# A change to a kernel

A Trainium2 kernel in raw Bass. Each change is traced through the code before it is run; then its result is given, and at the end why.

## The inputs

From the reference program:

~~~python
kernel_name = 'mk_adaln_d1_jaxref_r4_270ce2'
~~~

The reference program's inputs, by name, type and shape:

~~~text
L0_attn_x: float32 [16, 512, 256]
L0_attn_Wq: float32 [256, 256]
L0_attn_bq: float32 [256]
L0_attn_Wk: float32 [256, 256]
L0_attn_bk: float32 [256]
L0_attn_Wv: float32 [256, 256]
L0_attn_bv: float32 [256]
L0_attn_Wpos: float32 [256, 256]
L0_attn_bpos: float32 [256]
L0_attn_Wo: float32 [256, 256]
L0_attn_bo: float32 [256]
L0_ffn_router_w: float32 [16, 256]
L0_ffn_router_b: float32 [16]
L0_ffn_w1: float32 [1024, 256]
L0_ffn_b1: float32 [1024]
L0_ffn_w2: float32 [256, 1024]
L0_ffn_b2: float32 [256]
L0_c: float32 [16, 256]
L0_wmod: float32 [256, 1536]
~~~

## The kernel

This version passes the check below. Parts that the changes do not touch are left out, as marked.

~~~python
import numpy as np
import concourse.bass as bass
from concourse import mybir
f32 = mybir.dt.float32
f16 = mybir.dt.float16
bf16 = mybir.dt.bfloat16
ALU = mybir.AluOpType
ACT = mybir.ActivationFunctionType
AX = mybir.AxisListType
P = 128
B, T, D, H = 16, 512, 256, 16
DH = D // H
F = 1024
NBLK, TOPK = 16, 4
KD = D // P
NT = T // P
FT = F // P
R, S = 8, 64
G, BG = 4, 4
EW = T + S - 1
RW = 2 * T
WS = 16.0
W2S = 64.0
SOFT = 1.0 / (WS * WS * DH ** 0.5)
# ... lines 25 to 34 stand in the diff
    def __init__(self, eng, sem, base=0):
        self.eng, self.sem, self.base, self.n = eng, sem, base, 0
    def __call__(self, ins):
        self.n += 1
        ins.then_inc(self.sem, 1)
        self.eng.wait_ge(self.sem, self.base + self.n)
        return ins
def load_positions(sp, scr, dst, h, done):
    for r in range(R):
# ... lines 44 to 49 stand in the diff
    stats = sb("stats", [P, 2, NT, 6], f32)
    mv = sb("mv", [P, 2, NT, 2], f32)
    vare = sb("vare", [P, 2, NT], f32)
    rstd = sb("rstd", [P, 2, NT], f32)
# ... lines 54 to 57 left out
    w_full = sb("w_full", [P, KD, 3 * D], f32)
    w_hi = sb("w_hi", [P, KD, 3 * D], f16)
    w_lo = sb("w_lo", [P, KD, 3 * D], f16)
    wpos = sb("wpos", [P, KD, D], f32)
    wpos_hi = sb("wpos_hi", [P, KD, D], f16)
    wpos_lo = sb("wpos_lo", [P, KD, D], f16)
# ... lines 64 to 82 left out
    c_in, small_in = sem("c_in"), sem("small_in1")
# ... lines 84 to 95 left out
    whi_ready = sem("whi_ready")
    wlo_ready = sem("wlo_ready")
    poslo_ready = sem("poslo_ready")
# ... lines 99 to 111 left out
    v_ready = sem("v_ready")
# ... lines 113 to 119 left out
    passage = sem("passage")
# ... lines 121 to 123 left out
    x4 = io["x"].rearrange("b (t p) d -> b p t d", p=P)
    def load_x(eng, b, par):
        eng.dma_start(x_in[:, par], x4[bass.ds(b, 1)].rearrange("o p t d -> p (o t) d"))\
            .then_inc(x_loaded[par], 16)
    def store_rows(eng, b, par, hl, m):
        src, hs = (qk_hi, qk_lo)[hl], slice(m * H // KD, (m + 1) * H // KD)
        eng.dma_start(scr["qk"][hl, hs, bass.ds(b, 1)].rearrange("h o d i -> h (o d) i"), src[:, par, m])\
            .then_inc(out_done[par], 16)
    by_scalar = ((0, 2), (0, 3))
    with nc.Block() as block:
        @block.sync
        def _(sp):
            def store_qk(b, par):
                one = bass.ds(b, 1)
                for m in range(2 * KD):
                    sp.wait_ge(qklo_ready, 2 * KD * b + m + 1)
                    for hl, src in enumerate((qk_hi, qk_lo)):
                        if m < KD:
                            sp.dma_start(scr["q_split"][hl, :, m * P:(m + 1) * P, one, :]
# ... lines 143 to 146 left out
            kp = lambda ap: ap.rearrange("(k p) n -> p k n", p=P)
            sp.dma_start(ident[:, :], io["ident"]).then_inc(small_in, 16)
            load_x(sp, 0, 0)
            for n, w in enumerate(("wq", "wk", "wv")):
                sp.dma_start(w_full[:, :, n * D:(n + 1) * D], kp(io[w])).then_inc(w_in, 16)
            with nc.allow_non_contiguous_dma(reason="biases, 256 elements each"):
                for n, w in enumerate(("bq", "bk", "bpos")):
                    sp.dma_start(bias[:, n], io[w].rearrange("(k p) -> p k", p=P)).then_inc(small_in, 16)
            load_x(sp, 1, 1)
            for n, w in enumerate(("bo", "b2")):
                sp.dma_start(bob2[:, n], io[w].rearrange("(a n) -> a n", a=1).to_broadcast([B, D]))\
                    .then_inc(gates_in, 16)
            sp.dma_start(keep["bv"][:, :], io["bv2"]).then_inc(gates_in, 16)
# ... lines 160 to 162 left out
            for hl, part in enumerate((e_hi, e_lo)):
                for k in range(KD):
                    dst = scr["e"][hl, k * H // KD:(k + 1) * H // KD]
                    sp.dma_start(dst.rearrange("h d y -> (h d) y"), part[:, k]).then_inc(e_stored, 16)
            sp.wait_ge(e_stored, 16 * 2 * KD)
            for hp in (0, 1):
                load_positions(sp, scr, keep["e_shift"][hp], hp, keep["e_in"][hp])
            sp.wait_ge(rows_ready, 1)
            sp.dma_start(scr["rows"], rows[:, :, :]).then_inc(misc_done, 16)
# ... lines 172 to 178 left out
        def _(act):
            kp = lambda ap: ap.rearrange("(k p) n -> p k n", p=P)
            act.dma_start(cT[:, :, :], kp(io["cT"])).then_inc(c_in, 16)
            for n in range(3):
                cols = slice(2 * n * D, 2 * (n + 1) * D)
                act.dma_start(wmod[:, :, cols], kp(io["wmod"])[:, :, cols]).then_inc(wmod_in[n], 16)
                if n == 0:
                    act.dma_start(wpos[:, :, :], kp(io["wpos"])).then_inc(pos_in, 16)
            act.dma_start(enc[:, :, :, :], io["enc"]).then_inc(pos_in, 16)
            act.wait_ge(c_in, 16)
            nc.scalar.activation(c_e[:, :, :], cT[:, :, :], ACT.Exp, scale=-1.0).then_inc(e_neg, 1)
            def norm_out(b, par):
                act.wait_ge(t_ready, b + 1)
                for k in range(KD):
                    last_ = nc.scalar.activation(h_full[:, par, k], t_ps[:, k], ACT.Identity,
                                                 bias=mods[:, KD * SA + k, bass.ds(b, 1)],
                                                 scale=mods[:, KD * CA + k, bass.ds(b, 1)])
                last_.then_inc(h_ready, 1)
            def qkv_out(i, par):
# ... lines 198 to 203 left out
                for j in range(2):
                    act.wait_ge(v_ready, 2 * b + j + 1)
                    nc.scalar.copy(v_all[:, bass.ds(NT * b + 2 * j, 2), :], v_ps[:, j]).then_inc(v_stored, 1)
# ... lines 207 to 211 left out
            nc.scalar.mul(wpos_hi[:, :, :], wpos[:, :, :], WS).then_inc(whi_ready, 1)
            act.wait_ge(w_in, 48)
            nc.scalar.mul(w_hi[:, :, :], w_full[:, :, :], WS).then_inc(whi_ready, 1)
# ... lines 215 to 217 left out
            for par in (0, 1):
                act.sem_inc(out_done[par], 16 * OUTS)
# ... lines 220 to 240 left out
        def _(pool):
# ... lines 242 to 246 left out
            def low(b, par):
                pool.wait_ge(hi_ready, b + 1)
                nc.gpsimd.tensor_tensor(h_lo[:, par], h_full[:, par], h_hi[:, par], ALU.subtract)\
# ... lines 250 to 255 left out
        def _(dve):
            own = Chain(dve, dve_own)
            def norm(i, par):
# ... lines 259 to 263 left out
                alone(dve, passage)
# ... lines 265 to 269 left out
                for t in range(NT):
                    last_ = nc.vector.tensor_scalar(xn[:, par, t], x_in[:, par, t], mv[:, par, t, 0:1],
                                                    rstd[:, par, t:t + 1], ALU.subtract, ALU.mult)
# ... lines 273 to 276 left out
            def qk_low(b, par):
                for m in range(2 * KD):
                    dve.wait_ge(qkhi_ready, 2 * KD * b + m + 1)
                    nc.vector.scalar_tensor_tensor(out=qk_lo[:, par, m], in0=qk_ps[:, m],
                                                   scalar=bias[:, m // KD, m % KD:m % KD + 1],
                                                   in1=qk_hi[:, par, m], op0=ALU.add, op1=ALU.subtract)\
                        .then_inc(qklo_ready, 1)
            dve.wait_ge(e_neg, 1)
            own(nc.vector.tensor_scalar(c_r[:, :, :], c_e[:, :, :], 1.0, None, ALU.add))
            own(nc.vector.reciprocal(c_e[:, :, :], c_r[:, :, :]))
            nc.vector.tensor_tensor(silu[:, :, :], cT[:, :, :], c_e[:, :, :], ALU.mult).then_inc(silu_ready, 1)
            norm(0, 0)
            dve.wait_ge(small_in, 16 * NSMALL)
            nc.vector.tensor_scalar(bias[:, :, :], bias[:, :, :], WS, None, ALU.mult).then_inc(bias_ready, 1)
            dve.wait_ge(bias_ready, 1)
            first = qk_ps[:, 3, 0:2 * KD * B].rearrange("p (m b) -> p m b", b=B)
            dve.wait_ge(mods_ps, 1)
            own(nc.vector.tensor_copy(mods[:, KD * SA:KD * SA + KD], first[:, KD * SA:KD * SA + KD]))
# ... lines 295 to 306 stand in the diff
            own(nc.vector.tensor_copy(mods[:, KD * GA:], v_ps[:, 1].rearrange("p a n -> p (a n)")[:, 0:4 * KD * B]
                                      .rearrange("p (m b) -> p m b", b=B)))
            nc.vector.tensor_copy(g_row[:, :, :], v_ps[0:B, 0]).then_inc(gates_out, 1)
            for n in range(2 * KD):
                dve.wait_ge(ehi_ready, n + 1)
                nc.vector.scalar_tensor_tensor(out=e_lo[:, n // 2, (n % 2) * T:(n % 2) * T + T], in0=qk_ps[:, n],
                                               scalar=bias[:, 2, n // 2:n // 2 + 1],
                                               in1=e_hi[:, n // 2, (n % 2) * T:(n % 2) * T + T],
                                               op0=ALU.add, op1=ALU.subtract).then_inc(elo_ready, 1)
            own(nc.vector.tensor_scalar(mods[:, KD * CB:KD * CB + KD], mods[:, KD * CB:KD * CB + KD],
                                        1.0, None, ALU.add))
            dve.wait_ge(gates_in, 48)
            own(nc.vector.tensor_scalar(g_sign[:, :, :], g_row[:, :, :], 0.0, 2.0, ALU.is_ge, ALU.mult))
            own(nc.vector.tensor_scalar(g_sign[:, :, :], g_sign[:, :, :], -1.0, None, ALU.add))
            own(nc.vector.tensor_tensor(g_row[:, :, :], g_row[:, :, :], g_sign[:, :, :], ALU.mult))
            own(nc.vector.tensor_scalar(g_row[:, :, :], g_row[:, :, :], 0.25, None, ALU.max))
            own(nc.vector.tensor_tensor(g_row[:, :, :], g_row[:, :, :], g_sign[:, :, :], ALU.mult))
            own(nc.vector.tensor_scalar(rows[:, 1], g_row[:, 0], 1.0 / WS, None, ALU.mult))
            own(nc.vector.tensor_tensor(rows[:, 0], g_row[:, 0], bob2[:, 0], ALU.mult))
            own(nc.vector.tensor_scalar(rows[:, 2], g_row[:, 1], 1.0 / W2S, None, ALU.mult))
            nc.vector.tensor_tensor(rows[:, 3], g_row[:, 1], bob2[:, 1], ALU.mult).then_inc(rows_ready, 1)
# ... lines 328 to 337 left out
        def _(pe):
# ... lines 339 to 345 left out
            def qkv(b, par, first=False):
                pe.wait_ge(lo_ready, b + 1)
                parts = [(hi, w) for hi, w in ((h_hi, w_hi), (h_lo, w_hi), (h_hi, w_lo))]
# ... lines 349 to 360 left out
                for t in range(NT):
# ... lines 362 to 369 left out
                    if t % 2:
                        last_.then_inc(v_ready, 1)
# ... lines 372 to 380 left out
            pe.wait_ge(small_in, 16 * NSMALL)
# ... lines 382 to 391 left out
            pe.wait_ge(poslo_ready, 1)
            for n in range(2 * KD):
# ... lines 394 to 396 left out
                for k in range(KD):
                    for w, e in ((wpos_hi, 0), (wpos_lo, 0), (wpos_hi, 1)):
# ... lines 399 to 403 left out
            pe.wait_ge(wlo_ready, 1)
# ... lines 405 to 421 left out
def attend(nc, io, scr, keep, sb, pb, sem):
    v_all, ident = keep["v_all"], keep["ident"]
    NS = 4
    CH = 16
    NCH = S // CH
    q_rep = [sb(f"q_rep{i}", [P, G, T], f16) for i in (0, 1)]
    q_shift = [sb(f"q_shift{i}", [P, 2, B, S], f16) for i in (0, 1)]
    k_rep = [sb(f"k_rep{i}", [P, 2, G, T], f16) for i in (0, 1)]
# ... lines 430 to 432 left out
    stat_k = sb("stat_k", [P, NS, G, BG, R], f16)
    stat_e = sb("stat_e", [P, NS, 2, B, R], f16)
    neg_max = sb("neg_max", [P, NS], f32)
    shift = sb("shift", [P, NS], f32)
    probs = sb("probs", [P, NS, T], f32)
# ... lines 438 to 443 stand in the diff
    masks_in = sem("masks_in")
    head_in = [sem("head_in0"), sem("head_in1")]
    stat_ready = sem("stat_ready")
# ... lines 447 to 450 left out
    t_ready = [sem("t_ready0"), sem("t_ready1")]
    t_out = [sem("t_out0"), sem("t_out1")]
    v_ready = sem("v_ready2")
# ... lines 454 to 459 stand in the diff
    LAST = H * NCH
    SET = 3
    with nc.Block() as block:
        @block.sync
        def _(sp):
            sp.dma_start(mask_b[:, :, :], io["mask_b"]).then_inc(masks_in, 16)
            sp.dma_start(mask_r[:, :], io["mask_r"]).then_inc(masks_in, 16)
            def load_head(h, hp):
                rows = bass.ds(h * DH, DH)
                def inc(dst, src):
                    sp.dma_start(dst, src).then_inc(head_in[hp], 16)
                one = bass.ds(h, 1)
                half = BG * DH
                for hl in (0, 1):
                    inc(q_shift[hp][:, hl],
                        scr["q_split"][hl, :, rows, :, :].rearrange("r d b s -> r d (b s)"))
                    inc(q_rep[hp][half * hl:half * hl + half],
                        scr["qk"][hl, one].rearrange("o (g b) d i -> (o b d) g i", g=G))
                    for twice in (0, 1):
                        inc(k_rep[hp][half * twice:half * twice + half, hl],
                            scr["qk"][hl, bass.ds(h + H, 1)].rearrange("o (g b) d i -> (o b d) g i", g=G))
            def store_out(h):
# ... lines 482 to 487 stand in the diff
                for hp in (0, 1):
# ... lines 489 to 505 stand in the diff
                pool.wait_ge(s_ready, n + 1)
                q = q_rep[hp].rearrange("p g (r s) -> p g r s", r=R)[:, :, :, bass.ds(step, 1)]
                q = q.rearrange("p g r s -> p g (r s)").unsqueeze(2).to_broadcast([P, G, BG, R])
                m = mask_b[:, :, :].unsqueeze(1).to_broadcast([P, G, BG, R])
                nc.gpsimd.tensor_tensor(stat_k[:, u], q, m, ALU.mult).then_inc(stat_ready, 1)
                q = q_shift[hp][:, :, :, bass.ds(step, 1)].rearrange("p l b s -> p (l b) s")
                m = mask_r[:, :].unsqueeze(1).to_broadcast([P, 2 * B, R])
                nc.gpsimd.tensor_tensor(stat_e[:, u].rearrange("p l b r -> p (l b) r"),
                                        q.to_broadcast([P, 2 * B, R]), m, ALU.mult).then_inc(stat_ready, 1)
            with pool.Fori(0, H // 2) as hh:
                for hp in (0, 1):
                    pool.wait_ge(head_in[hp], 16 * LOADS * (hh + 1))
                    alone(pool, passage_pool)
                    with pool.Fori(0, S // NS) as k:
                        for u in range(NS):
                            stage(hh, hp, NS * k + u, hh * (2 * S) + (S * hp + u) + k * NS, u)
        @block.scalar
        def _(act):
            act.sem_inc(exp_done, NS)
            act.sem_inc(t_out[0], HC)
            act.sem_inc(o_ready, 1)
            def exp(n, u):
                act.wait_ge(shift_ready, n + 1)
                nc.scalar.activation(probs[:, u], s_ps[:, u], ACT.Exp, bias=shift[:, u:u + 1], scale=SOFT)\
                    .then_inc(exp_done, 1)
            def out_even(m, cp, q):
                act.wait_ge(t_ready[0], m + 1)
                nc.scalar.copy(probs_t[cp][:, :, :, bass.ds(q, 1)].rearrange("p j c q -> p j (c q)"),
                               t_ps[:, 0].rearrange("p (j c) -> p j c", j=NT)).then_inc(t_out[0], 1)
            def out_pv(step, at):
                act.wait_ge(pv_done, step + 1)
                nc.scalar.copy(o_acc[:, :, :, bass.ds(at, CH)],
                               o_ps[:, :, :].rearrange("p g (r s) -> p g r s", r=R)).then_inc(o_ready, 1)
            with act.Fori(0, H // 2) as hh:
                for hp in (0, 1):
                    with act.Fori(0, NCH // 2) as cc:
                        for cp in (0, 1):
                            chunk = hh * (2 * NCH) + (NCH * hp + cp) + cc * 2
# ... lines 544 to 552 left out
                            if cp:
                                act.wait_ge(o_stored, 16 * G * (hh * 2 + hp + 1))
                                out_pv(chunk, cc * (2 * CH))
                            else:
                                out_pv(chunk, (NCH - 1) * CH - cc * (2 * CH))
            act.wait_ge(o_stored, 16 * G * H)
            out_pv(LAST, (NCH - 1) * CH)
        @block.vector
        def _(dve):
            dve.sem_inc(t_out[1], HC)
            nc.vector.memset(v_head[:, :, :], WS).then_inc(v_ready, 1)
            def row_max(n, u):
# ... lines 565 to 568 left out
                nc.vector.tensor_scalar(shift[:, u:u + 1], neg_max[:, u:u + 1], SOFT, None, ALU.mult)\
                    .then_inc(shift_ready, 1)
            def out_odd(m, cp, q):
                dve.wait_ge(t_ready[1], m + 1)
                nc.vector.tensor_copy(probs_t[cp][:, :, :, bass.ds(q, 1)].rearrange("p j c q -> p j (c q)"),
                                      t_ps[:, 1].rearrange("p (j c) -> p j c", j=NT)).then_inc(t_out[1], 1)
            with dve.Fori(0, H // 2) as hh:
                for hp in (0, 1):
                    with dve.Fori(0, NCH // 2) as cc:
                        for cp in (0, 1):
                            chunk = hh * (2 * NCH) + (NCH * hp + cp) + cc * 2
                            if cp:
                                dve.wait_ge(pv_done, chunk)
                                nc.vector.tensor_copy(v_head[:, :, 0:DH],
                                                      v_all[:, :, bass.ds((hh * 2 + hp) * DH, DH)])\
                                    .then_inc(v_ready, 1)
# ... lines 585 to 588 left out
                            with dve.Fori(1, CH // NS) as k:
                                n, m = chunk * CH + k * NS, chunk * HC + k * 2
                                row_max(n, 0)
                                out_odd(m - 1, cp, NS * k - 1)
                                for u in range(1, NS):
# ... lines 594 to 599 stand in the diff
                pe.wait_ge(exp_done, n + 1)
                pe.wait_ge(stat_ready, n * 2 + 2)
                for i, (ql, el) in enumerate(((0, 0), (1, 0), (0, 1))):
                    nc.tensor.matmul(s_ps[:, u], stat_e[:, u, ql], e_shift[hp][:, el, bass.ds(at, T)],
                                     start=(i == 0), stop=False, skip_group_check=True)
                for kl in (0, 1):
                    for g in range(G):
                        last_ = nc.tensor.matmul(s_ps[32 * g:32 * g + 32, u], stat_k[:, u, g], k_rep[hp][:, kl, g],
# ... lines 608 to 617 left out
            def values(step, buf, copies):
                for par in (0, 1):
                    pe.wait_ge(t_out[par], step * HC + HC)
                pe.wait_ge(v_ready, copies)
                pe.wait_ge(o_ready, step + 1)
                for g in range(G):
                    for j in range(NT):
                        for b in range(BG):
                            bb = g * BG + b
                            last_ = nc.tensor.matmul(o_ps[32 * b:32 * b + 32, g], v_head[:, bb * NT + j],
                                                     probs_t[buf][:, j, bb * R:(bb + 1) * R, :],
                                                     start=(j == 0), stop=(j == NT - 1), skip_group_check=True)
                last_.then_inc(pv_done, 1)
            with pe.Fori(0, H // 2) as hh:
                for hp in (0, 1):
                    pe.wait_ge(head_in[hp], 16 * LOADS * (hh + 1))
                    pe.wait_ge(e_in[hp], 16 * R * (hh + 1))
                    alone(pe, passage_pe)
                    with pe.Fori(0, NCH // 2) as cc:
                        for cp in (0, 1):
                            chunk = hh * (2 * NCH) + (NCH * hp + cp) + cc * 2
                            at = cc * (-2 * CH) + (S - 1 - CH * cp)
                            def steps(k):
                                n, m = chunk * CH + k * NS, chunk * HC + k * 2
                                scores(hp, n, at + k * -NS, 0)
                                if k > 0:
                                    turn(n - 1, m - 1, 3)
                                scores(hp, n + 1, at + k * -NS - 1, 1)
                                scores(hp, n + 2, at + k * -NS - 2, 2)
                                turn(n, m, 0)
                                scores(hp, n + 3, at + k * -NS - 3, 3)
# ... lines 649 to 652 left out
                            values(chunk, 1 - cp, hh * NCH + (hp * (NCH // 2) + SET + cp) + cc)
                            turn(chunk * CH + (CH - 1), chunk * HC + (HC - 1), 3)
            values(LAST, 1, LAST // 2 + SET)
def ffn(nc, io, scr, keep, sb, pb, sem, out):
    mods, ident, bv = keep["mods"], keep["ident"], keep["bv"]
    NR = 8
    wo_full = sb("wo_full", [P, KD, D], f32)
    w1_full = sb("w1_full", [P, KD, F], f32)
    w2_full = sb("w2_full", [P, FT, D], f32)
    wo_hi, wo_lo = sb("wo_hi", [P, KD, D], f16), sb("wo_lo", [P, KD, D], f16)
    w1_hi, w1_lo = sb("w1_hi", [P, KD, F], f16), sb("w1_lo", [P, KD, F], f16)
    w2_hi, w2_lo = sb("w2_hi", [P, FT, D], f16), sb("w2_lo", [P, FT, D], f16)
    wr_full = sb("wr_full", [P, KD, NBLK], f32)
    wr_hi, wr_lo = sb("wr_hi", [P, KD, NBLK], f16), sb("wr_lo", [P, KD, NBLK], f16)
    b1 = sb("b1", [P, FT], f32)
    rb = sb("rb", [P, NBLK], f32)
# ... lines 669 to 675 stand in the diff
    ga_bo = sb("ga_bo", [P, 2, D], f32)
    gates = sb("gates", [P, 2, 3, D], f32)
    o_hi, o_lo = sb("o_hi", [P, KD, T], f16), sb("o_lo", [P, KD, T], f16)
# ... lines 679 to 700 left out
    y = sb("y", [P, 2, NT, D], f32)
    a_ps = pb("a_ps", [P, 2 * T], f32)
    l_ps = pb("l_ps", [P, NT, NBLK], f32)
# ... lines 704 to 714 stand in the diff
    y_out = [sem("f_y_out0"), sem("f_y_out1")]
    rlo_ready = [sem("f_rlo_ready0"), sem("f_rlo_ready1")]
    NB_IN = 6
    NOWN = 17
    last = B - 1
    with nc.Block() as block:
        @block.sync
# ... lines 722 to 738 stand in the diff
            def load_ahead(b, par):
# ... lines 740 to 760 stand in the diff
                    store(bb * 2 + par, par)
                    load_gates(bb * 2 + par + 2, par)
            for par in (0, 1):
                store(B - 2 + par, par)
            for par in (0, 1):
                sp.wait_ge(y_out[par], 16 * (B // 2) + 16)
        @block.scalar
        def _(act):
# ... lines 769 to 783 stand in the diff
                    last_ = nc.scalar.activation(o_hi[:, k], pv[:, par, k], ACT.Identity, bias=bv[:, k:k + 1])
                last_.then_inc(s["ohi_ready"], 1)
            def norm_out(b):
                act.wait_ge(s["t_ready"], b + 1)
                for k in range(KD):
                    last_ = nc.scalar.activation(h_full[:, k], a_ps[:, k * T:(k + 1) * T], ACT.Identity,
                                                 bias=mods[:, KD * SB + k, bass.ds(b, 1)],
                                                 scale=mods[:, KD * CB + k, bass.ds(b, 1)])
                last_.then_inc(s["h_ready"], 1)
            def router_exp(b):
                act.wait_ge(s["le_in"], b + 1)
                nc.scalar.activation(lg[:, 1], lg[:, 0], ACT.Exp).then_inc(s["le_out"], 1)
# ... lines 796 to 798 left out
            def relus(b, ms):
                for m in ms:
                    act.wait_ge(s["r_ready"], b * FT + m + 1)
                    act.wait_ge(rlo_ready[m % 2], (b + 1) * (FT // 2))
                    nc.scalar.activation(r_full[:, m % NR], r_ps[:, m % 2], ACT.Relu, bias=b1[:, m:m + 1],
                                         scale=1.0 / WS).then_inc(s["relu_ready"], 1)
                    nc.scalar.activation(r_hi[:, m], r_ps[:, m % 2], ACT.Relu, bias=b1[:, m:m + 1],
                                         scale=1.0 / WS).then_inc(s["relu_ready"], 1)
# ... lines 807 to 818 stand in the diff
            with act.Fori(0, B // 2 - 1) as bb:
                for par in (0, 1):
                    body(bb * 2 + par, par)
# ... lines 822 to 824 left out
        def _(pool):
            nc.gpsimd.memset(half[:, :], -0.5).then_inc(s["half_set"], 1)
            pool.sem_inc(rlo_ready[0], FT // 2)
            pool.wait_ge(s["half_set"], 1)
            def add_bo(b, par, i):
                pool.wait_ge(b_in[par], 16 * NB_IN * (i + 1))
                nc.gpsimd.tensor_tensor(x_bo[:, :, :], x_in[:, par],
                                        ga_bo[:, par].unsqueeze(1).to_broadcast([P, NT, D]), ALU.add)\
# ... lines 833 to 836 left out
            def add_b2(b, par):
                nc.gpsimd.tensor_tensor(x2_b2[:, par], x2[:, :, :],
                                        gates[:, par, 2].unsqueeze(1).to_broadcast([P, NT, D]), ALU.add)\
                    .then_inc(s["xb2_ready"], 1)
            def relu_low(b, ms):
                for m in ms:
                    pool.wait_ge(s["relu_ready"], b * (2 * FT) + 2 * m + 2)
                    nc.gpsimd.tensor_tensor(r_lo[:, m], r_full[:, m % NR], r_hi[:, m], ALU.subtract)\
# ... lines 845 to 857 left out
                for par in (0, 1):
                    body(bb * 2 + par, par, bb)
            body(B - 2, 0, 0, ahead=False)
# ... lines 861 to 878 stand in the diff
                dve.wait_ge(s["ohi_ready"], b + 1)
                for k in range(KD):
                    last_ = nc.vector.scalar_tensor_tensor(out=o_lo[:, k], in0=pv[:, par, k], scalar=bv[:, k:k + 1],
                                                           in1=o_hi[:, k], op0=ALU.add, op1=ALU.subtract)
                last_.then_inc(s["olo_ready"], 1)
            def residual_norm(b, par, i):
                own = Chain(dve, s["own"], base=b * NOWN)
                dve.wait_ge(g_in[par], 16 * (i + 1))
                dve.wait_ge(s["wo_ready"], b + 1)
                own(nc.vector.tensor_tensor(x2[:, :, :], a_ps[:, :].rearrange("p (t d) -> p t d", t=NT),
                                            gates[:, par, 0].unsqueeze(1).to_broadcast([P, NT, D]), ALU.mult))
                dve.wait_ge(s["xbo_ready"], b + 1)
                own(nc.vector.tensor_tensor(x2[:, :, :], x2[:, :, :], x_bo[:, :, :], ALU.add))
# ... lines 892 to 894 left out
                alone(dve, s["passage"])
# ... lines 896 to 900 left out
                for t in range(NT):
                    last_ = nc.vector.tensor_scalar(xn[:, t], x2[:, t], mv[:, t, 0:1], rstd[:, t:t + 1],
                                                    ALU.subtract, ALU.mult)
                last_.then_inc(s["xn_ready"], 1)
                return own
            def high(b):
# ... lines 907 to 909 left out
                nc.vector.tensor_tensor(h_lo[:, :, :], h_full[:, :, :], h_hi[:, :, :], ALU.subtract)\
                    .then_inc(s["lo_ready"], 1)
            def choose(b, own):
                wide = lambda ap: ap.unsqueeze(2).to_broadcast([P, NT, NBLK])
                z, e, p = lg[:, 0], lg[:, 1], lg[:, 2]
                dve.wait_ge(s["lg_ready"], b + 1)
                own(nc.vector.scalar_tensor_tensor(out=p, in0=l_ps[:, :, :], scalar=1.0 / WS,
                                                   in1=rb[:, :].unsqueeze(1).to_broadcast([P, NT, NBLK]),
                                                   op0=ALU.mult, op1=ALU.add))
                own(nc.vector.tensor_reduce(red[:, 0], p, AX.X, ALU.max))
                nc.vector.tensor_tensor(z, p, wide(red[:, 0]), ALU.subtract).then_inc(s["le_in"], 1)
                dve.wait_ge(s["le_out"], b + 1)
                own(nc.vector.tensor_reduce(red[:, 1], e, AX.X, ALU.add))
                own(nc.vector.reciprocal(red[:, 2], red[:, 1]))
                own(nc.vector.tensor_tensor(p, e, wide(red[:, 2]), ALU.mult))
                alone(dve, s["passage"])
                for t in range(NT):
                    nc.vector.max(top8[:, t], p[:, t]).then_inc(s["max_ready"], 1)
                dve.wait_ge(s["max_ready"], NT * (b + 1))
                least = top8[:, :, TOPK - 1:TOPK].to_broadcast([P, NT, NBLK])
                own(nc.vector.tensor_tensor(above[:, :, :], p, least, ALU.is_gt))
                own(nc.vector.tensor_tensor(ties[:, :, NBLK:], p, least, ALU.is_equal))
                own(nc.vector.tensor_reduce(red[:, 3], above[:, :, :], AX.X, ALU.add))
                src, dst = ties, run_a
                for d in (1, 2, 4, 8):
                    own(nc.vector.tensor_tensor(dst[:, :, NBLK:], src[:, :, NBLK:], src[:, :, NBLK - d:2 * NBLK - d],
                                                ALU.add))
                    src, dst = dst, run_b if dst is run_a else run_a
                own(nc.vector.tensor_tensor(keep_m[:, :, :], src[:, :, NBLK:], wide(red[:, 3]), ALU.add))
                own(nc.vector.scalar_tensor_tensor(out=keep_m[:, :, :], in0=keep_m[:, :, :], scalar=TOPK + 0.5,
                                                   in1=ties[:, :, NBLK:], op0=ALU.is_le, op1=ALU.mult))
                own(nc.vector.tensor_tensor(keep_m[:, :, :], keep_m[:, :, :], above[:, :, :], ALU.add))
                assert own.n == NOWN, own.n
                nc.vector.tensor_scalar(off[:, :, :], keep_m[:, :, :], -1.0, OFF, ALU.add, ALU.mult)\
                    .then_inc(s["off_ready"], 1)
            def relu_low(b, ms):
                for m in ms:
                    dve.wait_ge(s["relu_ready"], b * (2 * FT) + 2 * m + 2)
                    nc.vector.tensor_tensor(r_lo[:, m], r_full[:, m % NR], r_hi[:, m], ALU.subtract)\
                        .then_inc(rlo_ready[1], 1)
            def finish(b, par, i):
                dve.wait_ge(y_out[par], 16 * (i + 1))
                dve.wait_ge(s["f_ready"], b + 1)
                nc.vector.tensor_tensor(y[:, par], f_ps[:, :, :],
                                        gates[:, par, 1].unsqueeze(1).to_broadcast([P, NT, D]), ALU.mult)\
                    .then_inc(s["scaled"], 1)
                dve.wait_ge(s["scaled"], b + 1)
                dve.wait_ge(s["xb2_ready"], b + 1)
                nc.vector.tensor_tensor(y[:, par], y[:, par], x2_b2[:, par], ALU.add).then_inc(s["y_ready"], 1)
            def body(b, par, i, i_next, ahead=True):
                dve.wait_ge(s["xb2_ready"], b + 1)
# ... lines 961 to 982 stand in the diff
            body(B - 2, 0, B // 2 - 1, B // 2 - 1, ahead=False)
            relu_low(last, (1, 3, 5, 7))
            finish(last, 1, B // 2 - 1)
        @block.tensor
        def _(pe):
            def parts(a_hi, a_lo, b_hi, b_lo):
                return (a_hi, b_hi), (a_lo, b_hi), (a_hi, b_lo)
            def project_out(b):
                pe.wait_ge(s["olo_ready"], b + 1)
                for t in range(NT):
                    n = 0
                    for k in range(KD):
                        for o, w in parts(o_hi, o_lo, wo_hi, wo_lo):
# ... lines 996 to 1006 left out
            def logits(b):
                pe.wait_ge(s["lo_ready"], b + 1)
                for t in range(NT):
                    n = 0
                    for k in range(KD):
                        for h, w in parts(h_hi, h_lo, wr_hi, wr_lo):
# ... lines 1013 to 1021 left out
            def hidden(b, ms, first=False):
                for m in ms:
                    if not (first and m < 2):
                        pe.wait_ge(s["relu_ready"], b * (2 * FT) + 2 * m - 2)
                    cols = slice(m * P, (m + 1) * P)
                    n = 0
                    for k in range(KD):
                        for w, h in ((w1_hi, h_hi), (w1_hi, h_lo), (w1_lo, h_hi)):
# ... lines 1030 to 1035 left out
            def down(b, ts):
                for t in ts:
                    n = 0
                    for k in range(FT):
                        if t == 0:
                            pe.wait_ge(rlo_ready[k % 2], b * (FT // 2) + (k // 2 + 1 + FT // 2))
                        for r, w in parts(r_hi, r_lo, w2_hi, w2_lo):
# ... lines 1043 to 1045 left out
                if NT - 1 in ts:
                    last_.then_inc(s["f_ready"], 1)
            def body(b, first=False):
# ... lines 1049 to 1051 left out
                turn(b + 1)
                if not first:
                    pe.wait_ge(s["y_ready"], b)
# ... lines 1055 to 1066 stand in the diff
                for par in (0, 1):
                    body(bb * 2 + par)
            body(B - 2)
            turn_mask(last)
            hidden(last, range(0, FT))
            pe.wait_ge(s["y_ready"], last)
            down(last, range(0, NT))
def program(nc, io, out):
    scr = {
        "qk": nc.dram_tensor("qk_scratch", [2, 2 * H, B, DH, T], f16, kind="Internal").ap(),
# ... lines 1077 to 1083 stand in the diff
    def tools(ctx):
        return (lambda n, sh, dt: ctx.enter_context(nc.sbuf_tensor(n, sh, dt)),
                lambda n, sh, dt: ctx.enter_context(nc.psum_tensor(n, sh, dt)),
                lambda n: ctx.enter_context(nc.semaphore(n)))
    with ExitStack() as whole:
        sb = tools(whole)[0]
# ... lines 1090 to 1096 left out
        with ExitStack() as values:
            keep["v_all"] = tools(values)[0]("v_all", [P, B * NT, D], f32)
            for part in (project, attend):
                with ExitStack() as ctx:
                    part(nc, io, scr, keep, *tools(ctx))
        with ExitStack() as ctx:
            ffn(nc, io, scr, keep, *tools(ctx), out)
def kernel(**inputs):
# ... lines 1105 to 1117 left out
    mask_b = np.zeros((2, BG, DH, BG, R), np.float16)
    for b in range(BG):
        mask_b[:, b, :, b, :] = 1
    mask_r = np.zeros((R, DH, R), np.float16)
# ... lines 1122 to 1126 left out
    arrays = {
        "x": a["x"], "cT": a["c"].T, "wmod": a["wmod"], "ident": np.eye(P, dtype=np.float32),
        "wq": a["Wq"], "wk": a["Wk"], "wv": a["Wv"], "wpos": a["Wpos"], "enc": encT,
        "bq": a["bq"], "bk": a["bk"], "bpos": a["bpos"], "bo": a["bo"], "b2": a["b2"],
        "bv2": a["bv"].reshape(KD, P).T, "wo": a["Wo"], "rwT": a["router_w"].T, "rb": a["router_b"],
        "w1T": a["w1"].T, "b1_2": a["b1"].reshape(FT, P).T, "w2T": a["w2"].T,
# ... lines 1133 to 1137 left out
    io = {k: nc.dram_tensor("in_" + k, v.shape, mybir.dt.from_np(v.dtype), kind="ExternalInput").ap()
          for k, v in arrays.items()}
    out = nc.dram_tensor("out_x", (B, T, D), f32, kind="ExternalOutput").ap()
    program(nc, io, out)
    r = run_bass_kernel_spmd(nc, [{"in_" + k: v for k, v in arrays.items()}], core_ids=[0])
    return r.results[0]["out_x"]
~~~

## The check

Each version is built for the chip and then run in the instruction-level simulator with its race detector on. The run must end, and the outputs must be finite and agree with the reference within bounds. A version can fail by a data race, a semaphore race, a deadlock, NaN or inf, wrong values, a read of memory that it has not written, or a refusal by the build. The simulator fills memory that was never written with NaN and refuses most reads of bytes that still belong to an earlier tile.

## Change 1, to the kernel above

~~~diff
--- before.py
+++ after.py
@@ -25,10 +25,8 @@
 EPS = 1e-5
 OFF = float(2 ** 60)
 SA, CA, GA, SB, CB, GB = range(6)
-def split_weight(dve, chain, hi, lo, full, scale):
-    chain(dve.tensor_scalar(full, full, scale, None, ALU.mult))
-    chain(dve.tensor_copy(hi, full))
-    return chain(dve.tensor_tensor(lo, full, hi, ALU.subtract))
+def low_part(dve, lo, hi, full, scale):
+    return dve.scalar_tensor_tensor(out=lo, in0=full, scalar=scale, in1=hi, op0=ALU.mult, op1=ALU.subtract)
 def alone(eng, passage):
     eng.sem_inc(passage, 1)
 class Chain:
@@ -44,6 +42,10 @@
         at = T - S - S * r
         sp.dma_start(dst[r * DH:(r + 1) * DH, :, 0:EW],
                      scr["e"][:, bass.ds(h, 1), :, at:at + EW].rearrange("l o d y -> (o d) l y")).then_inc(done, 16)
+def spread_sums(sp, scr, name, h, sums, store):
+    a = scr["o"][bass.ds(h, 1), DH] if name == "o" else scr["inv"][bass.ds(h, 1)]
+    a = a.rearrange("o b (c i) -> (o b c) i", i=B * T // P)
+    return sp.dma_start(a, sums[:, :]) if store else sp.dma_start(sums[:, :], a)
 def project(nc, io, scr, keep, sb, pb, sem):
     v_all, mods, ident = keep["v_all"], keep["mods"], keep["ident"]
     x_in = sb("x_in", [P, 2, NT, D], f32)
@@ -295,12 +297,9 @@
             nc.vector.tensor_scalar(mods[:, KD * CA:KD * CA + KD], first[:, KD * CA:KD * CA + KD],
                                     1.0, None, ALU.add).then_inc(mods_ready, 1)
             dve.wait_ge(whi_ready, 1)
-            nc.vector.scalar_tensor_tensor(out=wpos_lo[:, :, :], in0=wpos[:, :, :], scalar=WS,
-                                           in1=wpos_hi[:, :, :], op0=ALU.mult, op1=ALU.subtract)\
-                .then_inc(poslo_ready, 1)
+            low_part(nc.vector, wpos_lo[:, :, :], wpos_hi[:, :, :], wpos[:, :, :], WS).then_inc(poslo_ready, 1)
             dve.wait_ge(whi_ready, 2)
-            nc.vector.scalar_tensor_tensor(out=w_lo[:, :, :], in0=w_full[:, :, :], scalar=WS, in1=w_hi[:, :, :],
-                                           op0=ALU.mult, op1=ALU.subtract).then_inc(wlo_ready, 1)
+            low_part(nc.vector, w_lo[:, :, :], w_hi[:, :, :], w_full[:, :, :], WS).then_inc(wlo_ready, 1)
             high(0, 0)
             norm(0, 1)
             dve.wait_ge(mods_ps, 2)
@@ -438,6 +437,7 @@
     probs_t = [sb(f"probs_t{i}", [P, NT, B * R, CH], f32) for i in (0, 1)]
     v_head = sb("v_head", [P, B * NT, 2 * DH], f32)
     o_acc = sb("o_acc", [P, G, R, S], f32)
+    head_sums = sb("head_sums", [P, B * T // P], f32)
     s_ps = pb("s_ps", [P, NS, T], f32)
     t_ps = pb("t_ps2", [P, 2, T], f32)
     o_ps = pb("o_ps", [P, G, P], f32)
@@ -454,6 +454,7 @@
     pv_done = sem("pv_done")
     o_ready = sem("o_ready")
     o_stored = sem("o_stored")
+    sums_in, inv_ready, inv_stored = sem("sums_in"), sem("inv_ready"), sem("inv_stored")
     passage_pe, passage_pool = sem("passage_pe"), sem("passage_pool")
     LOADS = 8
     HC = CH // 2
@@ -482,6 +483,13 @@
                 for g in range(G):
                     dst = scr["o"][bass.ds(h, 1), :, g * BG:(g + 1) * BG, :].rearrange("o m b i -> b (o m) i")
                     sp.dma_start(dst, o_acc[:, g]).then_inc(o_stored, 16)
+            def load_sums(h):
+                sp.wait_ge(o_stored, 16 * G * (h + 1))
+                spread_sums(sp, scr, "o", h, head_sums, False).then_inc(sums_in, 16)
+            def store_inv(h):
+                sp.wait_ge(inv_ready, h + 1)
+                spread_sums(sp, scr, "inv", h, head_sums, True).then_inc(inv_stored, 16)
+            sp.sem_inc(inv_stored, 16)
             load_head(0, 0)
             load_head(1, 1)
             with sp.Fori(0, H // 2 - 1) as hh:
@@ -489,17 +497,26 @@
                     h = 2 * hh + hp
                     sp.wait_ge(o_ready, NCH * h + 2)
                     store_out(h)
+                    sp.wait_ge(inv_stored, 16 * h + 16)
+                    load_sums(h)
                     sp.wait_ge(s_ready, S * (h + 1) + NS)
                     load_head(h + 2, hp)
                     load_positions(sp, scr, e_shift[hp], h + 2, e_in[hp])
-            for h in (H - 2, H - 1, H):
+                    store_inv(h)
+            for h in (H - 2, H - 1):
                 sp.wait_ge(o_ready, NCH * h + 2)
                 store_out(h)
+                sp.wait_ge(inv_stored, 16 * h + 16)
+                load_sums(h)
+                store_inv(h)
+            sp.wait_ge(o_ready, NCH * H + 2)
+            store_out(H)
+            sp.wait_ge(inv_stored, 16 * H + 16)
             sp.wait_ge(o_stored, 16 * G * (H + 1))
         @block.gpsimd
         def _(pool):
             nc.gpsimd.memset(probs_t[1][:, :, :, :], 0.0).then_inc(v_ready, 1)
-            nc.gpsimd.memset(o_acc[:, :, :, :], 0.0).then_inc(v_ready, 1)
+            nc.gpsimd.memset(o_acc[:, :, :, :], 1.0).then_inc(v_ready, 1)
             pool.sem_inc(s_ready, NS)
             pool.wait_ge(masks_in, 32)
             def stage(hh, hp, step, n, u):
@@ -594,6 +611,8 @@
                                     row_max(n + u, u)
                                 out_odd(m, cp, NS * k + 1)
                             out_odd(chunk * HC + (HC - 1), cp, CH - 1)
+                    dve.wait_ge(sums_in, 16 * (hh * 2 + hp + 1))
+                    nc.vector.reciprocal(head_sums[:, :], head_sums[:, :]).then_inc(inv_ready, 1)
         @block.tensor
         def _(pe):
             def scores(hp, n, at, u):
@@ -669,7 +688,7 @@
     ident_b = sb("ident_b", [P, P], bf16)
     spread = sb("spread", [NBLK, F], bf16)
     half = sb("half3", [P, NT], f32)
-    sums = sb("sums", [P, B * T * H // P], f32)
+    sums = sb("sums", [P, B * T // P], f32)
     x_in = sb("x_in3", [P, 2, NT, D], f32)
     pv = sb("pv", [P, 2, KD, T], f32)
     inv = sb("inv", [P, 2, KD, T], f32)
@@ -704,11 +723,11 @@
     m_ps = pb("m_ps", [NBLK, T], bf16)
     r_ps = pb("r_ps", [P, 2, T], f32)
     f_ps = pb("f_ps", [P, NT, D], f32)
-    names = ("sums_in", "sums_out", "inv_ready", "w_in0", "w_in1", "w_in2", "w_in3", "small_in", "w_split", "own",
+    names = ("sums_in", "sums_out", "inv_ready", "w_in0", "w_in1", "w_in2", "small_in", "w_split", "whi_ready", "own",
              "half_set", "pv_scaled", "ohi_ready", "olo_ready", "xbo_ready", "wo_ready", "x2_ready", "stats_ready", "aggr_ready", "max_ready",
              "vare_ready", "rstd_ready", "xb2_ready", "xn_ready", "t_ready", "h_ready", "hi_ready", "lo_ready",
              "lg_ready", "le_in", "le_out", "off_ready", "offt_ps", "offt_ready", "r_ready", "relu_ready",
-             "f_ready", "y_ready", "setup_own", "passage", "scaled")
+             "f_ready", "y_ready", "zeros_set", "passage", "scaled")
     s = {n: sem("f_" + n) for n in names}
     b_in = [sem("f_b_in0"), sem("f_b_in1")]
     g_in = [sem("f_g_in0"), sem("f_g_in1")]
@@ -722,17 +741,20 @@
         def _(sp):
             x4 = io["x"].rearrange("b (t p) d -> b p t d", p=P)
             out4 = out.rearrange("b (t p) d -> b p t d", p=P)
+            def halves(k):
+                return slice(1 + k * H // KD, 1 + (k + 1) * H // KD)
+            def load_inv(b, par):
+                for k in range(KD):
+                    sp.dma_start(inv[:, par, k], scr["inv"][halves(k), bass.ds(b, 1), :]
+                                 .to_broadcast([H // KD, DH, T])).then_inc(b_in[par], 16)
             def load(b, par):
                 def inc(dst, src):
                     sp.dma_start(dst, src).then_inc(b_in[par], 16)
                 one = bass.ds(b, 1)
+                for k in range(KD):
+                    inc(pv[:, par, k], scr["o"][halves(k), 0:DH, one, :].rearrange("h d o i -> h d (o i)"))
                 inc(x_in[:, par], x4[one].rearrange("o p t d -> p (o t) d"))
                 inc(ga_bo[:, par], scr["rows"][one, 0, :].to_broadcast([P, D]))
-                for k in range(KD):
-                    hs = slice(1 + k * H // KD, 1 + (k + 1) * H // KD)
-                    inc(pv[:, par, k], scr["o"][hs, 0:DH, one, :].rearrange("h d o i -> h d (o i)"))
-                    hs = slice(k * H // KD, (k + 1) * H // KD)
-                    inc(inv[:, par, k], scr["inv"][hs, one, :].to_broadcast([H // KD, DH, T]))
             def load_gates(b, par):
                 sp.dma_start(gates[:, par], scr["rows"][bass.ds(b, 1), 1:4, :].to_broadcast([P, 3, D]))\
                     .then_inc(g_in[par], 16)
@@ -740,21 +762,21 @@
                 sp.wait_ge(s["olo_ready"], b + 1)
                 sp.wait_ge(s["xbo_ready"], b + 1)
                 load(b + 2, par)
+                load_inv(b + 2, par)
             def store(b, par):
                 sp.wait_ge(s["y_ready"], b + 1)
                 sp.dma_start(out4[bass.ds(b, 1)].rearrange("o p t d -> p (o t) d"), y[:, par])\
                     .then_inc(y_out[par], 16)
-            sp.dma_start(sums[:, :],
-                         scr["o"][1:, DH, :, :].rearrange("h (b c) i -> h b (c i)", b=P // H))\
-                .then_inc(s["sums_in"], 16)
+            spread_sums(sp, scr, "o", H, sums, False).then_inc(s["sums_in"], 16)
+            load(0, 0)
             sp.wait_ge(s["inv_ready"], 1)
-            sp.dma_start(scr["inv"].rearrange("h (b c) i -> h b (c i)", b=P // H),
-                         sums[:, :]).then_inc(s["sums_out"], 16)
+            spread_sums(sp, scr, "inv", H, sums, True).then_inc(s["sums_out"], 16)
             sp.wait_ge(s["sums_out"], 16)
-            load(0, 0)
-            for par in (0, 1):
-                load_gates(par, par)
+            load_inv(0, 0)
+            load_gates(0, 0)
             load(1, 1)
+            load_inv(1, 1)
+            load_gates(1, 1)
             with sp.Fori(0, B // 2 - 1) as bb:
                 for par in (0, 1):
                     load_ahead(bb * 2 + par, par)
@@ -769,15 +791,17 @@
             kp = lambda ap: ap.rearrange("(k p) n -> p k n", p=P)
             act.dma_start(wo_full[:, :, :], kp(io["wo"])).then_inc(s["w_in0"], 16)
             act.dma_start(wr_full[:, :, :], kp(io["rwT"])).then_inc(s["w_in0"], 16)
-            act.dma_start(w1_full[:, :, :], kp(io["w1T"])).then_inc(s["w_in1"], 16)
-            act.dma_start(w2_full[:, :, :], kp(io["w2T"])).then_inc(s["w_in2"], 16)
             for dst, src in ((b1[:, :], io["b1_2"]), (rb[:, :], io["rb"].rearrange("(a n) -> a n", a=1)
                                                       .to_broadcast([P, NBLK])),
                              (ident_b[:, :], io["ident_b"]), (spread[:, :], io["spread"])):
                 act.dma_start(dst, src).then_inc(s["small_in"], 16)
+            act.dma_start(w1_full[:, :, :], kp(io["w1T"])).then_inc(s["w_in1"], 16)
+            act.dma_start(w2_full[:, :, :], kp(io["w2T"])).then_inc(s["w_in2"], 16)
             act.sem_inc(y_out[0], 16)
             act.sem_inc(y_out[1], 16)
             act.wait_ge(s["small_in"], 64)
+            def high_weight(hi, full, scale):
+                nc.scalar.mul(hi[:, :, :], full[:, :, :], scale).then_inc(s["whi_ready"], 1)
             def o_high(b, par):
                 act.wait_ge(s["pv_scaled"], b + 1)
                 for k in range(KD):
@@ -807,12 +831,19 @@
             def body(b, par, ahead=True):
                 relus(b, range(0, FT))
                 norm_out(b + 1)
-                router_exp(b + 1)
                 if ahead:
                     o_high(b + 2, par)
+                router_exp(b + 1)
                 router_mask(b + 1)
+            act.wait_ge(s["w_in0"], 32)
+            high_weight(wo_hi, wo_full, WS)
+            high_weight(wr_hi, wr_full, WS)
             o_high(0, 0)
+            act.wait_ge(s["w_in1"], 16)
+            high_weight(w1_hi, w1_full, WS)
             o_high(1, 1)
+            act.wait_ge(s["w_in2"], 16)
+            high_weight(w2_hi, w2_full, W2S)
             norm_out(0)
             router_exp(0)
             router_mask(0)
@@ -861,18 +892,14 @@
             relu_low(last, (0, 2, 4, 6))
         @block.vector
         def _(dve):
-            setup = Chain(dve, s["setup_own"])
             dve.wait_ge(s["sums_in"], 16)
             nc.vector.reciprocal(sums[:, :], sums[:, :]).then_inc(s["inv_ready"], 1)
-            def split(hi, lo, w, scale):
-                split_weight(nc.vector, setup, hi[:, :, :], lo[:, :, :], w[:, :, :], scale)
-            dve.wait_ge(s["w_in0"], 32)
-            split(wr_hi, wr_lo, wr_full, WS)
-            split(wo_hi, wo_lo, wo_full, WS)
-            dve.sem_inc(s["w_split"], 1)
             for buf in (ties, run_a, run_b):
-                setup(nc.vector.memset(buf[:, :, :], 0.0))
-            dve.wait_ge(s["small_in"], 64)
+                nc.vector.memset(buf[:, :, :], 0.0).then_inc(s["zeros_set"], 1)
+            dve.wait_ge(s["zeros_set"], 3)
+            def low_weight(n, lo, hi, full, scale):
+                dve.wait_ge(s["whi_ready"], n + 1)
+                low_part(nc.vector, lo[:, :, :], hi[:, :, :], full[:, :, :], scale).then_inc(s["w_split"], 1)
             def scale_pv(b, par, i):
                 dve.wait_ge(b_in[par], 16 * NB_IN * (i + 1))
                 nc.vector.tensor_tensor(pv[:, par], pv[:, par], inv[:, par], ALU.mult).then_inc(s["pv_scaled"], 1)
@@ -961,22 +988,21 @@
                 own = residual_norm(b + 1, 1 - par, i_next)
                 relu_low(b, (1, 3, 5, 7))
                 high(b + 1)
-                choose(b + 1, own)
                 if ahead:
                     scale_pv(b + 2, par, i + 1)
+                choose(b + 1, own)
                 finish(b, par, i)
             dve.sem_inc(rlo_ready[1], FT // 2)
+            low_weight(0, wo_lo, wo_hi, wo_full, WS)
+            low_weight(1, wr_lo, wr_hi, wr_full, WS)
+            dve.wait_ge(s["small_in"], 64)
             scale_pv(0, 0, 0)
+            low_weight(2, w1_lo, w1_hi, w1_full, WS)
             own0 = residual_norm(0, 0, 0)
             scale_pv(1, 1, 0)
             high(0)
+            low_weight(3, w2_lo, w2_hi, w2_full, W2S)
             choose(0, own0)
-            dve.wait_ge(s["w_in1"], 16)
-            split(w1_hi, w1_lo, w1_full, WS)
-            dve.sem_inc(s["w_split"], 1)
-            dve.wait_ge(s["w_in2"], 16)
-            split(w2_hi, w2_lo, w2_full, W2S)
-            dve.sem_inc(s["w_split"], 1)
             with dve.Fori(0, B // 2 - 1) as bb:
                 for par in (0, 1):
                     body(bb * 2 + par, par, bb, bb + par)
@@ -1055,12 +1081,12 @@
                 down(b, (0, 1))
                 logits(b + 1)
                 down(b, (2, 3))
-            pe.wait_ge(s["w_split"], 1)
+            pe.wait_ge(s["w_split"], 2)
             pe.wait_ge(s["small_in"], 64)
             project_out(0)
             turn(0)
             logits(0)
-            pe.wait_ge(s["w_split"], 3)
+            pe.wait_ge(s["w_split"], 4)
             body(0, first=True)
             body(1)
             with nc.Fori(1, B // 2 - 1, engines=[pe.engine], hint_back_edge=True) as bb:
@@ -1077,7 +1103,7 @@
         "q_split": nc.dram_tensor("qs_scratch", [2, R, D, B, S], f16, kind="Internal").ap(),
         "e": nc.dram_tensor("e_scratch", [2, H, DH, RW], f16, kind="Internal").ap(),
         "o": nc.dram_tensor("o_scratch", [H + 1, 2 * DH, B, T], f32, kind="Internal").ap(),
-        "inv": nc.dram_tensor("inv_scratch", [H, B, T], f32, kind="Internal").ap(),
+        "inv": nc.dram_tensor("inv_scratch", [H + 1, B, T], f32, kind="Internal").ap(),
         "rows": nc.dram_tensor("rows_scratch", [B, 4, D], f32, kind="Internal").ap(),
     }
     from contextlib import ExitStack
~~~

### Trace

1. The hunks, in order.
- `split_weight` goes, and `low_part` (one `scalar_tensor_tensor`) arrives. `project` uses it for `wpos_lo` and `w_lo`.
- `spread_sums` moves one slot of sums between `scr["o"]` or `scr["inv"]` and a [128, 64] tile.
- `attend` gains `head_sums`, `sums_in`, `inv_ready`, `inv_stored`, the SP calls `load_sums` and `store_inv`, and one DVE reciprocal per head. The `o_acc` memset becomes 1.0.
- `ffn`: `sums` shrinks and semaphore names change. `load` splits into `load` and `load_inv`.
- `ffn`: the weight high parts move to ACT and the low parts stay on DVE. `w_split` thresholds become 2 and 4, and `o_high`/`scale_pv` move ahead of the router work.
- `scr["inv"]` grows to H + 1 slots.

2. `project`. Do the arguments keep their roles? `low_part(nc.vector, wpos_lo, wpos_hi, wpos, WS)` gives `out=wpos_lo`, `in0=wpos`, `in1=wpos_hi`, with multiply then subtract. This equals the removed call, and so does the `w_lo` call. The waits on `whi_ready` 1 and 2 remain.

3. Shape of `spread_sums`. `i = B*T//P = 64` and `c = 8`. `scr["o"][ds(h,1), DH]` is [1,16,512]. b steps 512 and c steps 64 eight times, so (b c) merges to 128 rows of 64. The inv slot has the same layout. The tile is [128,64], so the shapes agree. Both orders of elements match, so inv[h,b,t] is the reciprocal of o[h,DH,b,t].

4. Slot numbering. `store_out(h)` runs once `o_ready` is `NCH*h + 2`, when the last chunk of head h-1 has just been copied. Slot h therefore holds head h-1, and slot 0 holds no head. `halves(k)` reads slots 1..8 and 9..16 for both `pv` and `inv`. Slots 1..15 are inverted in `attend`, slot 16 in `ffn` through `spread_sums(..., H, ...)`. Nothing later reads slot 0.

5. Semaphores of the new loop. `inv_stored` starts at 16. At h=0 the wait is 16, at h=7 it is 128 = 16 + 7*16, at h=15 it is 256 = 16 + 15*16, and the final wait is 272. Each equals everything issued so far, so the previous `store_inv` has landed before `head_sums` is overwritten. `load_sums(h)` waits `16*G*(h+1)`, all four stores of each slot so far. DVE waits `16*(h+1)` on `sums_in` before the reciprocal, and SP waits `inv_ready` h+1 before storing. A DMA has landed only when its full increment is in, and these waits use full counts.

6. Can SP and DVE wait on each other? `store_inv(h)` needs DVE at the end of head h. DVE there needs PE to finish head h, whose ACT copies need `o_stored` for h+1 stores, issued before. The loads for head h+1 went out one iteration earlier. `store_out(h+1)` comes after `store_inv(h)`, and ACT needs it only at chunk 1 of head h+1. No cycle appears. In the tail, `store_inv(15)` needs DVE's last reciprocal, and ACT's final `out_pv(LAST)` needs `o_stored` 1024, which `store_out(15)` completes. That also ends.

7. What values does the h=0 reciprocal see? Slot 0 is stored when `o_ready` reaches 2: `act.sem_inc(o_ready, 1)` plus one `out_pv`. That `out_pv(0, 48)` writes columns 48..63 of every `o_acc[:, g, r]`, over the new 1.0. Its source is `o_ps` from `values(0, 1, SET)`: `v_head` times `probs_t[1]`, with `SET = 3` covering the DVE memset and both Pool memsets.
`nc.gpsimd.memset(probs_t[1][:, :, :, :], 0.0)` stands unchanged. Chunk 0 has cp=0, so its copies go to `probs_t[0]`. `probs_t[1]` is still zero.
Row DH = 16 of each batch is WS times 0, summed, which is exactly 0.

8. Could that zero be gone before the store? `out_pv(1, 0)` waits for `o_stored` 64, so the stored image is the one after `out_pv(0, 48)` alone. Its columns 0..47 are 1.0 and 48..63 are 0. Thus scr["o"][0,16,b,r*64+48..r*64+63] is 0 for every b and r. `load_sums(0)` reads these into `head_sums`, a quarter of it. `nc.vector.reciprocal(head_sums, head_sums)` at the end of head 0 then divides by 0 and gives inf. The memset to 1.0 protects only the columns which the first copy does not reach. Before the change slot 0 was never inverted, since the removed load read `scr["o"][1:, DH]`.

9. Does this inf reach the output? `store_inv(0)` puts it into inv slot 0, which step 4 shows unread. The next `load_sums(1)` overwrites `head_sums` whole. The output would stay right, so the fault is a non-finite value on the way. It occurs on every schedule.

10. `ffn` loads. `load` issues 2 + 1 + 1 and `load_inv` 2, which makes `NB_IN = 6`. `load_inv(0,0)` follows the wait on `sums_out` 16. `load_ahead(b)` waits on `olo_ready` and `xbo_ready` b+1, so `pv`, `inv`, `x_in` and `ga_bo` of that parity are free.

11. `ffn` weights. ACT produces `whi_ready` 1, 2 (wo, wr), then 3 (w1), then 4 (w2), and DVE waits in the same order. ACT's `o_high(0,0)` needs `pv_scaled` 1, which DVE gives in `scale_pv(0,0,0)` before `low_weight(2)`. `o_high(1,1)` needs `pv_scaled` 2, given after `residual_norm(0)`, which needs `wo_ready` from PE. PE starts at `w_split` 2, already met. `low_weight(3)` needs ACT past `o_high(1,1)`, also met by `scale_pv(1)`. PE's second wait is 4, all four weights. No hang follows.

12. Reordered bodies. Is `o_hi` rewritten while PE reads it? `o_high(b+2)` follows `norm_out(b+1)`, whose `t_ready` lies after `project_out(b+1)`. DVE's `scale_pv(b+2)` follows `residual_norm(b+1)`, which waited on `wo_ready`. ACT now runs `o_high` before `router_exp`, and DVE issues `scale_pv` before `choose`, so the orders match. The three zero memsets are covered by `zeros_set` 3, and `own.n` is unaffected.

13. Space. `attend` gains 256 bytes per partition and `ffn` loses 3840. The total for `attend` cannot be formed from the printed lines.

14. Weighing. The ordering and counts close, and the output path is sound. The certain event is the reciprocal of zero for the placeholder slot in head 0, met long before `ffn`. The forecast is inf on the way; the remaining doubt is that these values are never consumed, so a check confined to outputs would not meet them.

Verdict before the run: it produces NaN or inf (chance of passing: 27 in 100).

### Result

The version produced NaN or inf.

~~~text
NonfiniteError: head_sums has 2048 nonfinite elements, 25%
~~~

## Trying a fix

Steps 7 and 8 found this fault: `head_sums` holds 128 * 64 = 8192 elements, and the zero columns make 16 * 8 * 16 = 2048 of them, the 25% reported. The placeholder product must be nonzero, so `probs_t[1]` needs a nonzero seed, as `o_acc` already has.

~~~diff
--- before.py
+++ after.py
@@ -516,5 +516,5 @@
         @block.gpsimd
         def _(pool):
-            nc.gpsimd.memset(probs_t[1][:, :, :, :], 0.0).then_inc(v_ready, 1)
+            nc.gpsimd.memset(probs_t[1][:, :, :, :], 1.0).then_inc(v_ready, 1)
             nc.gpsimd.memset(o_acc[:, :, :, :], 1.0).then_inc(v_ready, 1)
             pool.sem_inc(s_ready, NS)
~~~

With ones in `probs_t[1]`, `values(0, 1, SET)` sums 512 products of `WS`, giving 8192 in row `DH`; its reciprocal is finite, and the untouched columns hold 1.0. Slot 0 stays unread by `ffn`, and chunk 1 overwrites `probs_t[1]` before its real use. No count, wait or space changes. The remaining risk is a fault after head 0 that the early stop hid, in the new head loop or the reordered `ffn` setup. Chance of passing: 88 in 100.

The patched version passed the check.

The run confirms that nonzero ones in `probs_t[1]` remove the zero before the reciprocal, and that no later fault in the head loop or the reordered `ffn` fails this check; the patched version was not run on a chip. The patch cures the fault with the same order of events and gives up no overlap or part of the change. Another place to mend is the head loop, which could leave slot 0 uninverted.

## Why change 1 failed

The rule, from the check and the message, is that inf on the way can fail the run even where no output uses it. By the code only the checker objects to this one: `halves(k)` and the whole overwrite by `load_sums(1)` keep it from the outputs (not run on a chip). Before the change the zero memset was harmless, because the removed load took `scr["o"][1:, DH, :, :]` and left the placeholder uninverted.

The trace in hindsight. The forecast was right. Step 8 decided it, on the buffer contents from step 7 and the slot numbering of step 4. The first run settles the doubt left in step 14, whether inf in a value that no output uses would be met: it is. Step 13 left the space total of `attend` open on unprinted lines; the version was built and ran as far as this reciprocal, so the total fitted. That run stopped before the `ffn` steps 10 to 12; the patched version ran through them and passed, which agrees with the orderings closed there.

To carry over. When a change puts a reciprocal, or another operation that can give NaN or inf, into a loop whose first trip handles a placeholder slot, compute the placeholder's value from every initial memset and the first copy over it; one non-zero memset may cover only part of the tile.
